# Transformer block: modulated layer norm, rotary attention, top-one expert layer

A Trainium2 kernel in raw Bass, and a series of changes to it. Each change is traced through the code, then its result is given.

`schedule` assigns named stages to steps for five engines, each engine walks its own list over `steps`, and semaphores order the engines against each other. Layer norm, query and key projection, rotation and a split into three bf16 parts prepare `qrows` and `krows` per batch, with batch 0 prepared at negative steps. Score tiles pass through `s_ps` for row maxima and part of the denominators, turned scores pass through `t_ps` for the exponentials, and value products gather in `o_ps`. Most other tensor-engine results share the bank `side`, where `side_full` counts fills and `side_read` counts reads. For each batch the top-one expert sum builds in `y_ps`, and `finish` weighs it, gates it and adds it to `xs`.

## The inputs

The reference program's inputs, by name, type and shape:

~~~text
L0_attn_x: float32 [4, 512, 128]
L0_attn_w_q: float32 [128, 128]
L0_attn_w_k: float32 [128, 128]
L0_attn_w_v: float32 [128, 128]
L0_attn_w_o: float32 [128, 128]
L0_ffn_router_w: float32 [8, 128]
L0_ffn_router_b: float32 [8]
L0_ffn_expert_w: float32 [8, 128, 128]
L0_ffn_expert_b: float32 [8, 128]
L0_c: float32 [4, 128]
L0_wmod: float32 [128, 768]
~~~

## The kernel

This version passes the check below.

~~~python
from contextlib import ExitStack
import concourse.bass as bass
from concourse import mybir
F32 = mybir.dt.float32
BF16 = mybir.dt.bfloat16
ALU = mybir.AluOpType
ACT = mybir.ActivationFunctionType
AX_X = mybir.AxisListType.X
B, S, D = 4, 512, 128
H, HD, E = 16, 8, 8
P = 128
NT = S // P
G = 4
UB = H // G
NU = B * UB
TU = G * NT
TILES = NU * TU
PARTS = 3
ROWS = PARTS * PARTS * HD
PAD = 96
MROW = 96
SLOT = 2 * HD
EPS = 1e-5
SUMMED = 2
BANKS = ((0,), (1,), (2, 3))
TB = G * len(BANKS)
TILE_ORDER = (0, 2, 1, 3)
ST_LAG = 26
PV_LAG = ST_LAG + TU + 1
PV_STEPS = 11
def first_query(j):
    return P * min(j, SUMMED)
def place(j, q):
    return (S - P) * j + q
def bank_step(s):
    n, i = divmod(s, NT)
    return n * len(BANKS) + i if i < len(BANKS) and 0 <= n < NU * G else None
def schedule():
    at = {e: {} for e in ("pe", "act", "dve", "pool", "sp")}
    def put(step, batch, part, **stage):
        for engine, name in stage.items():
            for one in ([name] if isinstance(name, str) else name):
                at[engine].setdefault(step, []).append((one, batch, part))
    period = TILES // B
    for b in range(B):
        r = period * (b - 1) + 9 if b else -40
        put(r - 3, b, 0, dve="ln_stats")
        put(r - 2, b, 0, pool="ln_scale")
        put(r, b, 0, act="ln_apply")
        put(r + 3, b, 0, pe="x_turn")
        put(r + 4, b, 0, act="h_make")
        for n, p in enumerate((5, 7, 13, 15)):
            if b:
                put(r + p, b, n, pe="project")
                put(r + p + 1, b, n, dve="rotate")
            else:
                put(r + (5, 6, 8, 8)[n], b, n, pe="project_first", dve="rotate_first")
        cutter = "pool" if b else "dve"
        for x, o in ((0, 9), (1, 17)) if b else ((0, 7), (1, 8)):
            put(r + o, b, x, **{cutter: "rope_add"})
            put(r + o + 1, b, x, act="part_one")
            put(r + o + 2, b, x, **{cutter: "rest_one"})
            put(r + o + 3, b, x, act="part_two")
            put(r + o + 4, b, x, **{cutter: "part_three"})
            o = o + 7 if b else o + 1
            for n, name in enumerate(LOADS):
                put(r + o + 2 * n, b, x, **{"pool" if (b, x) == (0, 1) and n < 2 else "sp": name})
        v = r + 37 if b else r + 17
        put(v, b, 0, pe="project_v")
        put(v + 1, b, 0, act="v_make")
    put(-42, 0, 0, dve="silu")
    put(-41, 0, 0, dve="modulation")
    put(-38, 0, 0, pe="gate_make")
    put(-36, 0, 1, pe="gate_make")
    for g in range(2):
        put(-20, 0, g, dve="gate")
    for u in range(NU):
        s = TU * (u + 1)
        put(s, u, 0, pool="max_split")
        put(s + 4, u, 0, pe="max_turn")
        put(s + 4, u, 0, act="max_copy")
        put(s + 4, u, 0, sp="max_load")
    for b in range(B):
        e = period * b
        for w in range(2):
            o = e + TU + PV_LAG + PV_STEPS + 2 * TU * w
            put(o, b, w, act="o_copy")
            put(o + 2, b, w, pe="o_turn")
            put(o + 3, b, w, dve="o_norm")
        o += 4
        put(o, b, 0, pe="n_turn")
        put(o + 1, b, 0, act="n_copy")
        put(o + 2, b, 0, pe="out_project")
        put(o + 3, b, 0, dve="residual")
        put(o + 4, b, 1, dve="ln_stats")
        put(o + 5, b, 1, pool="ln_scale")
        put(o + 7, b, 1, act="ln_apply")
        put(o + 12, b, 1, pe="x_turn")
        put(o + 13, b, 1, act="h_make")
        put(o + 14, b, 0, pe="route")
        put(o + 15, b, 0, act="route_copy")
        put(o + 16, b, 0, pe="route_turn")
        put(o + 17, b, 0, dve="logits")
        put(o + 18, b, 0, act="route_exp")
        put(o + 19, b, 0, dve="choose")
        put(o + 22, b, 0, pe="choice_turn")
        put(o + 23, b, 0, act="choice_copy")
        o = e + 2 * period
        for x, p in enumerate((2, 6, 10, 18, 26, 28, 30, 32)):
            put(o + p, b, x, pe="spread")
            put(o + p + 1, b, x, dve="mask")
            if x == 0:
                put(o + p, b, 0, pe="bias")
            else:
                put(o + p, b, x - 1, pe="expert")
        put(o + p + 2, b, E - 1, pe="expert")
        put(o + p + 3, b, 0, dve="finish", sp="store")
    return at
FILLS = ("x_turn", "project", "project_v", "max_turn", "o_turn", "n_turn", "out_project", "route",
         "route_turn", "choice_turn", "spread")
CUTS = ("rope_add", "rest_one", "part_three")
LOADS = ("load_one", "load_two", "load_three")
def fill_numbers(pe_stages):
    n, order = {}, 0
    for step in sorted(pe_stages):
        for stage in pe_stages[step]:
            if stage[0] in FILLS:
                n[stage] = order
                order += 1
    return n
def numbers(stages, name):
    n = {}
    for step in sorted(stages):
        for stage in stages[step]:
            if stage[0] == name:
                n[stage[1:]] = len(n)
    return n
def reuse(act_stages, fill):
    read_by = {"ln_apply": "x_turn", "o_copy": "o_turn"}
    before, free = None, {}
    for step in sorted(act_stages):
        for stage in act_stages[step]:
            if stage[0] in read_by:
                if before:
                    free[stage] = fill[before] + 1
                before = (read_by[stage[0]], *stage[1:])
    return free
def adaln_block(nc, x, cT, wmod, w_qk, w_v, w_o, rope, ident, identb, kpad, w_route, b_route, ranks,
                w_experts, b_experts, out):
    at = schedule()
    fill = fill_numbers(at["pe"])
    ln_no = numbers(at["act"], "ln_apply")
    xn_free = reuse(at["act"], fill)
    first, last = min(min(v) for v in at.values()), max(max(v) for v in at.values())
    steps = range(first, last + 1)
    with ExitStack() as ctx:
        def sb(name, shape, dt=F32):
            return ctx.enter_context(nc.sbuf_tensor(name, shape, dt))
        def psum(name):
            return ctx.enter_context(nc.psum_tensor(name, [P, 512], F32))
        def sem(name):
            return ctx.enter_context(nc.semaphore(name))
        ident_s = sb("ident_s", [P, P])
        identb_s = sb("identb_s", [P, P], BF16)
        rope_s = sb("rope_s", [P, 4, S])
        wqk_s = sb("wqk_s", [P, 4, P])
        wv_s = sb("wv_s", [P, P])
        wog = sb("wog", [P, B, P])
        wr_s = sb("wr_s", [P, 32])
        br_s = sb("br_s", [P, E])
        ranks_s = sb("ranks_s", [P, E])
        we_s = sb("we_s", [P, E, P])
        be_s = sb("be_s", [P, NT * P])
        ones_w = sb("ones_w", [P, 2, 32])
        minus_half = sb("minus_half", [P, NT])
        c_s = sb("c_s", [P, B])
        c_e = sb("c_e", [P, B])
        silu = sb("silu", [P, B])
        modc = sb("modc", [P, 4, B])
        gate = sb("gate", [P, B * D])
        xs = sb("xs", [P, B, NT, D])
        stats = sb("stats", [P, NT, 6])
        mv = sb("mv", [P, NT, 2])
        lnw = sb("lnw", [P, 3, NT])
        xn = sb("xn", [P, NT, D])
        osum = xn[:, :, :].rearrange("p j d -> p (j d)")
        hT = sb("hT", [P, 2, S])
        rot = sb("rot", [P, 2, S])
        qk = sb("qk", [P, S])
        part = sb("part", [P, 2, PARTS, S], BF16)
        qrows = sb("qrows", [P, 2, H * S], BF16)
        krows = sb("krows", [P, 2, H * S], BF16)
        vals = sb("vals", [P, 2, NT, H, 32])
        negmax = sb("negmax", [P, 2, TU])
        mrest = sb("mrest", [P, TU])
        mparts = sb("mparts", [P, 2, PARTS, TU], BF16)
        mturned = sb("mturned", [PARTS * TU, 2, P], BF16)
        probs = sb("probs", [P, 2, G, place(NT - 1, S)])
        wmod_s = probs[:, 1, 0, 0:6 * D]
        wo_s = probs[:, 1, 1, 0:P]
        upper = sb("upper", [P, G, S])
        dsum = sb("dsum", [P, 2, 2, NT, 8])
        den = sb("den", [P, NT, 8])
        rden = sb("rden", [P, NT, 8])
        on = sb("on", [P, NT, 2, 8, HD])
        onT = sb("onT", [P, S])
        gate_a = onT
        lgT = sb("lgT", [P, P])
        choiceT = lgT
        lg = sb("lg", [P, 4, NT, E])
        rsmall = sb("rsmall", [P, 4, NT])
        choice = sb("choice", [P, NT, 32])
        choiceb = sb("choiceb", [P, NT, E], BF16)
        hm = sb("hm", [P, 2, S])
        s_ps = [psum(f"s_ps{i}") for i in range(3)]
        t_ps = [psum(f"t_ps{i}") for i in range(2)]
        o_ps, y_ps, side = psum("o_ps"), psum("y_ps"), psum("side")
        sideb = side[:, :].bitcast(BF16)
        first_banks = (s_ps[0], s_ps[1], s_ps[2], t_ps[1])
        side4 = side[:, :].rearrange("p (j c) -> p j c", j=NT)
        in_x = [sem(f"in_x{b}") for b in range(B)]
        in_c, in_mod, in_ident, in_qk, in_rope, in_v = (
            sem(n) for n in ("in_c", "in_mod", "in_ident", "in_qk", "in_rope", "in_v"))
        in_wo, in_pad, in_moe = sem("in_wo"), sem("in_pad"), sem("in_moe")
        rows_in = [[sem(f"{n}rows_in{i}") for i in range(2)] for n in "qk"]
        early_k_in = sem("early_k_in")
        max_in = [sem(f"max_in{i}") for i in range(2)]
        stored = sem("stored")
        c_exp, silu_done, mod_made, modc_done, gate_done = (
            sem(n) for n in ("c_exp", "silu_done", "mod_made", "modc_done", "gate_done"))
        fixed_set = sem("fixed_set")
        ln_stats_done, ln_scaled, xn_done = sem("ln_stats_done"), sem("ln_scaled"), sem("xn_done")
        side_full, side_read = sem("side_full"), sem("side_read")
        roped, one_done, rest_done, two_done, three_done = (
            sem(n) for n in ("roped", "one_done", "rest_done", "two_done", "three_done"))
        s_full, max_done, max_parts = (sem(n) for n in ("s_full", "max_done", "max_parts"))
        t_full, exp_done, masked, upper_used, pv_done = (
            sem(n) for n in ("t_full", "exp_done", "masked", "upper_used", "pv_done"))
        o_copied = sem("o_copied")
        lg_done, lg_exp, chosen, weighed = (sem(n) for n in ("lg_done", "lg_exp", "chosen", "weighed"))
        first_made = sem("first_made")
        summed, dsum_set = sem("summed"), sem("dsum_set")
        experts_done, y_read, y_done = sem("experts_done"), sem("y_read"), sem("y_done")
        dve_chain, pool_chain = sem("dve_chain"), sem("pool_chain")
        def sums_to(n):
            return n // NT * SUMMED + sum(j < SUMMED for j in TILE_ORDER[:n % NT + 1])
        def unit(n):
            return n // TU, n % TU // NT, TILE_ORDER[n % NT]
        def diagonal(u, g):
            a = probs[:, u % 2, g, 0:P]
            return bass.AP(a.tensor, a.offset, [a.ap[0], [place(1, P) - place(0, 0), NT], [1, P]])
        def load(queue, b, xq, i):
            rows = (qrows, krows)[xq]
            queue.wait_ge((one_done, two_done, three_done)[i], 2 * b + xq + 1)
            if b >= 2:
                queue.wait_ge(t_full, TB * UB * (b - 1))
            for j in range(PARTS):
                r = HD * (PARTS * i + j if xq == 0 else PARTS * j + i)
                queue.dma_start(rows[r:r + HD, b % 2, :], part[:, xq, i, :]).then_inc(
                    early_k_in if (b, xq) == (0, 1) and i < 2 else rows_in[xq][b % 2], 16)
        def loaded(b, x):
            n = 16 * PARTS * PARTS * (b // 2 + 1)
            if x == 0 or b % 2:
                return [(rows_in[x][b % 2], n)]
            early = 16 * PARTS * 2
            return [(rows_in[x][0], n - early), (early_k_in, early)]
        def cut_buffers(b, x):
            return (upper[:, 0:2, :], upper[:, 2, :]) if b == 0 and x == 1 else (rot, qk[:, :])
        def cut(engine, name, b, x):
            turned, whole = cut_buffers(b, x)
            if name == "rope_add":
                if b:
                    engine.wait_ge(side_read, fill["project", b, 2 * x + 1] + 1)
                if b:
                    engine.wait_ge(three_done, 2 * b + x)
                engine.tensor_tensor(whole, turned[:, 0, :], turned[:, 1, :], ALU.add).then_inc(roped, 1)
                engine.wait_ge(roped, 2 * b + x + 1)
            if name == "rest_one":
                engine.wait_ge(one_done, 2 * b + x + 1)
                engine.tensor_tensor(whole, whole, part[:, x, 0, :], ALU.subtract).then_inc(rest_done, 1)
                engine.wait_ge(rest_done, 2 * b + x + 1)
            if name == "part_three":
                engine.wait_ge(two_done, 2 * b + x + 1)
                engine.tensor_tensor(part[:, x, 2, :], whole, part[:, x, 1, :],
                                     ALU.subtract).then_inc(three_done, 1)
        block = ctx.enter_context(nc.Block())
        @block.sync
        def _(sp):
            def token_rows(a, b):
                return a[b].rearrange("(j p) d -> p j d", p=P)
            sp.dma_start(xs[:, 0], token_rows(x, 0)).then_inc(in_x[0], 16)
            sp.dma_start(ident_s[:, :], ident).then_inc(in_ident, 16)
            sp.dma_start(identb_s[:, :], identb).then_inc(in_ident, 16)
            sp.dma_start(wqk_s[:, :, :], w_qk).then_inc(in_qk, 16)
            sp.dma_start(rope_s[:, :, :], rope).then_inc(in_rope, 16)
            sp.dma_start(wv_s[:, :], w_v).then_inc(in_v, 16)
            for i in range(2):
                sp.dma_start(qrows[ROWS:PAD, i, :], kpad[0:PAD - ROWS, :]).then_inc(in_pad, 16)
                sp.dma_start(krows[ROWS:MROW + PARTS, i, :], kpad).then_inc(in_pad, 16)
            sp.dma_start(wo_s, w_o).then_inc(in_wo, 16)
            for b in range(1, B):
                sp.dma_start(xs[:, b], token_rows(x, b)).then_inc(in_x[b], 16)
            for dst, src in ((wr_s[:, :], w_route), (br_s[:, :], b_route), (ranks_s[:, :], ranks),
                             (we_s[:, :, :], w_experts), (be_s[:, :], b_experts)):
                sp.dma_start(dst, src).then_inc(in_moe, 16)
            for s in steps:
                for name, b, p in at["sp"].get(s, []):
                    if name in LOADS:
                        load(sp, b, p, LOADS.index(name))
                    if name == "max_load":
                        sp.wait_ge(side_read, fill["max_turn", b, 0] + 1)
                        h = G * (b % UB)
                        sp.dma_start(qrows[MROW:MROW + PARTS, b // UB % 2, h * S:(h + G) * S],
                                     mturned[:, b % 2, :]).then_inc(max_in[b % 2], 16)
                    if name == "store":
                        sp.wait_ge(y_done, b + 1)
                        sp.dma_start(token_rows(out, b), xs[:, b]).then_inc(stored, 16)
            sp.wait_ge(stored, 16 * B)
        @block.tensor
        def _(pe):
            pe.wait_ge(silu_done, 1)
            pe.wait_ge(in_mod, 16)
            for n, j in enumerate((0, 1, 3, 4)):
                mm = pe.matmul(t_ps[0][:, n * B:(n + 1) * B], wmod_s[:, j * D:(j + 1) * D], silu[:, :],
                               start=(n == 0), stop=True, skip_group_check=True)
            mm.then_inc(mod_made, 1)
            def begin(stage):
                if fill[stage]:
                    pe.wait_ge(side_read, fill[stage])
            def turn(src, stage):
                for j in range(NT):
                    mm = pe.transpose(side[:, j * P:(j + 1) * P], src(j), ident_s[:, :])
                mm.then_inc(side_full, 1)
            def side_stage(stage):
                name, b, p = stage
                if name in FILLS:
                    begin(stage)
                if name == "x_turn":
                    pe.wait_ge(in_ident, 32)
                    for j in range(NT):
                        pe.wait_ge(xn_done, NT * ln_no[b, p] + j + 1)
                        mm = pe.transpose(side[:, j * P:(j + 1) * P], xn[:, j, :], ident_s[:, :])
                    mm.then_inc(side_full, 1)
                if name == "gate_make":
                    bank, j = ((o_ps, 2), (y_ps, 5))[p]
                    for i in range(B):
                        mm = pe.matmul(bank[:, i * D:(i + 1) * D], silu[:, i:i + 1].broadcast_to((P, P)),
                                       wmod_s[:, j * D:(j + 1) * D], start=(i == 0), stop=True,
                                       skip_group_check=True)
                    mm.then_inc(mod_made, 1)
                if name == "project_first":
                    pe.wait_ge(in_qk, 16)
                    pe.wait_ge(side_read, fill["x_turn", b, 0] + 1)
                    pe.matmul(first_banks[p][:, :], wqk_s[:, p, :], hT[:, 0, :], start=True,
                              stop=True).then_inc(first_made, 1)
                if name == "project":
                    pe.wait_ge(in_qk, 16)
                    if p == 0:
                        pe.wait_ge(side_read, fill["x_turn", b, 0] + 1)
                    pe.matmul(side[:, :], wqk_s[:, p, :], hT[:, 0, :], start=True, stop=True).then_inc(side_full, 1)
                if name == "project_v":
                    pe.wait_ge(in_v, 16)
                    for j in range(NT):
                        mm = pe.matmul(side[:, j * P:(j + 1) * P], hT[:, 0, j * P:(j + 1) * P], wv_s[:, :],
                                       start=(j == 0), stop=True, skip_group_check=True)
                    mm.then_inc(side_full, 1)
                if name == "max_turn":
                    pe.wait_ge(max_parts, b + 1)
                    pe.transpose(sideb[0:PARTS * TU, 0:P], mparts[:, b % 2].rearrange("p a t -> p (a t)"),
                                 identb_s[:, :]).then_inc(side_full, 1)
                if name == "o_turn":
                    pe.wait_ge(o_copied, 2 * b + p + 1)
                    turn(lambda j: osum[:, j * P:(j + 1) * P], stage)
                if name == "n_turn":
                    pe.wait_ge(side_read, fill["o_turn", b, 1] + 1)
                    turn(lambda j: on[:, j].rearrange("p w g d -> p (w g d)"), stage)
                if name == "out_project":
                    pe.wait_ge(side_read, fill["n_turn", b, 0] + 1)
                    pe.wait_ge(gate_done, 1)
                    for j in range(NT):
                        mm = pe.matmul(side[:, j * P:(j + 1) * P], onT[:, j * P:(j + 1) * P], wog[:, b, :],
                                       start=(j == 0), stop=True, skip_group_check=True)
                    mm.then_inc(side_full, 1)
                if name == "route":
                    pe.wait_ge(side_read, fill["x_turn", b, 1] + 1)
                    pe.wait_ge(in_moe, 80)
                    for j in range(NT):
                        mm = pe.matmul(side[32 * j:32 * j + 32, 0:P], wr_s[:, :], hT[:, 1, j * P:(j + 1) * P],
                                       start=True, stop=True)
                    mm.then_inc(side_full, 1)
                if name == "route_turn":
                    pe.wait_ge(side_read, fill["route", b, 0] + 1)
                    pe.transpose(side[:, 0:P], lgT[:, :], ident_s[:, :]).then_inc(side_full, 1)
                if name == "choice_turn":
                    pe.wait_ge(chosen, 2 * b + 2)
                    pe.transpose(side[:, 0:P], choice[:, :, :].rearrange("p j e -> p (j e)"),
                                 ident_s[:, :]).then_inc(side_full, 1)
                if name == "bias":
                    pe.wait_ge(side_read, fill["choice_turn", b, 0] + 1)
                    pe.wait_ge(gate_done, 2)
                    if b:
                        pe.wait_ge(y_read, b)
                    pe.matmul(y_ps[:, :], choiceT[:, :], be_s[:, :], start=True, stop=False, skip_group_check=True)
                if name == "spread":
                    for j in range(NT):
                        mm = pe.matmul(side[:, j * P:(j + 1) * P], choiceb[:, j, p:p + 1].broadcast_to((P, P)),
                                       identb_s[:, :], start=(j == 0), stop=True, skip_group_check=True)
                    mm.then_inc(side_full, 1)
                if name == "expert":
                    pe.wait_ge(side_read, fill["spread", b, p] + 1)
                    for j in range(NT):
                        mm = pe.matmul(y_ps[:, j * P:(j + 1) * P], hm[:, p % 2, j * P:(j + 1) * P], we_s[:, p, :],
                                       start=False, stop=(p == E - 1), skip_group_check=True)
                    mm.then_inc(experts_done, 1)
            def score(n):
                u, g, j = unit(n)
                b, h = u // UB, G * (u % UB) + g
                if n % (TILES // B) == 0:
                    pe.wait_ge(in_pad, 64)
                    for xq in range(2):
                        for semaphore, value in loaded(b, xq):
                            pe.wait_ge(semaphore, value)
                if n >= 3:
                    if unit(n - 3)[2] < SUMMED:
                        pe.wait_ge(summed, sums_to(n - 3))
                    else:
                        pe.wait_ge(max_done, n - 2)
                pe.matmul(s_ps[n % 3][:, :], qrows[0:PAD, b % 2, h * S + j * P:h * S + (j + 1) * P],
                          krows[0:PAD, b % 2, h * S:(h + 1) * S], start=True, stop=True).then_inc(s_full, 1)
            def score_turned(n):
                u, g, k = n // TB, n % TB // len(BANKS), n % len(BANKS)
                b, h = u // UB, G * (u % UB) + g
                if n % TB == 0:
                    pe.wait_ge(max_in[u % 2], 16 * (u // 2 + 1))
                if n >= 2:
                    pe.wait_ge(exp_done, n - 1)
                at_col = 0
                for j in BANKS[k]:
                    q = first_query(j)
                    mm = pe.matmul(t_ps[n % 2][:, at_col:at_col + S - q],
                                   krows[0:MROW + PARTS, b % 2, h * S + j * P:h * S + (j + 1) * P],
                                   qrows[0:MROW + PARTS, b % 2, h * S + q:(h + 1) * S],
                                   start=(at_col == 0), stop=True, skip_group_check=True)
                    at_col += S - q
                mm.then_inc(t_full, 1)
            after = [j for j in range(NT) if j * P > first_query(j)]
            kinds = [("upper", 0)] + [("values", j) for j in range(NT)] + [("after", j) for j in after]
            products = {i * (PV_STEPS - 1) // (len(kinds) - 1): kind for i, kind in enumerate(kinds)}
            def value_step(n):
                u, i = n // TU, n % TU
                b, w, r = u // UB, u % UB // 2, u % 2
                if i == 0:
                    pe.wait_ge(masked, G * (u + 1))
                    pe.wait_ge(fixed_set, 1)
                    pe.wait_ge(gate_done, 1)
                    if r == 0 and u >= 2:
                        pe.wait_ge(o_copied, u // 2)
                    if u % UB == 0:
                        pe.wait_ge(side_read, fill["project_v", b, 0] + 1)
                kind, j = products.get(i, (None, 0))
                for g in range(G):
                    rows = slice(32 * g, 32 * g + 32)
                    if kind == "upper":
                        mm = pe.matmul(o_ps[rows, :], ones_w[:, r, :], upper[:, g, :], start=(r == 0), stop=False,
                                       skip_group_check=True)
                        if g == G - 1:
                            mm.then_inc(upper_used, 1)
                    if kind == "after":
                        q = first_query(j)
                        mm = pe.matmul(o_ps[rows, q:j * P], ones_w[:, r, :],
                                       probs[:, u % 2, g, place(j, q):place(j, j * P)],
                                       start=False, stop=False, skip_group_check=True)
                    if kind == "values":
                        mm = pe.matmul(o_ps[rows, j * P:S], vals[:, b % 2, j, 8 * r + 4 * w + g, :],
                                       probs[:, u % 2, g, place(j, j * P):place(j, S)],
                                       start=False, stop=(j == NT - 1), skip_group_check=True)
                if i == max(products):
                    mm.then_inc(pv_done, 1)
            for s in steps:
                if 0 <= s < TILES:
                    score(s)
                n = bank_step(s - ST_LAG)
                if n is not None:
                    score_turned(n)
                if 0 <= s - PV_LAG < TILES:
                    value_step(s - PV_LAG)
                for stage in at["pe"].get(s, []):
                    side_stage(stage)
        @block.scalar
        def _(act):
            act.dma_start(c_s[:, :], cT).then_inc(in_c, 16)
            act.dma_start(wmod_s, wmod).then_inc(in_mod, 16)
            act.wait_ge(in_c, 16)
            act.activation(c_e[:, :], c_s[:, :], ACT.Exp, scale=-1.0).then_inc(c_exp, 1)
            def side_stage(stage):
                name, b, p = stage
                if name == "ln_apply":
                    n = ln_no[b, p]
                    act.wait_ge(ln_scaled, n + 1)
                    if stage in xn_free:
                        act.wait_ge(side_full, xn_free[stage])
                    for j in range(NT):
                        act.activation(xn[:, j, :], xs[:, b, j, :], ACT.Identity, bias=lnw[:, 2, j:j + 1],
                                       scale=lnw[:, 1, j:j + 1]).then_inc(xn_done, 1)
                if name == "h_make":
                    act.wait_ge(modc_done, 1)
                    act.wait_ge(side_full, fill["x_turn", b, p] + 1)
                    act.activation(hT[:, p, :], side[:, :], ACT.Identity, bias=modc[:, 2 * p, b:b + 1],
                                   scale=modc[:, 2 * p + 1, b:b + 1]).then_inc(side_read, 1)
                if name == "part_one":
                    act.wait_ge(roped, 2 * b + p + 1)
                    if b:
                        for semaphore, value in loaded(b - 1, p):
                            act.wait_ge(semaphore, value)
                    act.copy(part[:, p, 0, :], cut_buffers(b, p)[1]).then_inc(one_done, 1)
                if name == "part_two":
                    act.wait_ge(rest_done, 2 * b + p + 1)
                    act.copy(part[:, p, 1, :], cut_buffers(b, p)[1]).then_inc(two_done, 1)
                if name == "v_make":
                    act.wait_ge(side_full, fill["project_v", b, 0] + 1)
                    act.wait_ge(fixed_set, 1)
                    if b >= 2:
                        act.wait_ge(pv_done, UB * (b - 1))
                    src = side[:, :].rearrange("p (j r h d) -> p j r h d", j=NT, r=2, h=8)
                    for r in range(2):
                        last_op = act.copy(vals[:, b % 2, :, 8 * r:8 * r + 8, SLOT * r:SLOT * r + HD], src[:, :, r])
                    last_op.then_inc(side_read, 1)
                if name == "max_copy":
                    act.wait_ge(side_full, fill["max_turn", b, 0] + 1)
                    if b >= 2:
                        act.wait_ge(max_in[b % 2], 16 * (b // 2))
                    act.copy(mturned[:, b % 2, :], sideb[0:PARTS * TU, 0:P]).then_inc(side_read, 1)
                if name == "o_copy":
                    act.wait_ge(pv_done, UB * b + 2 * p + 2)
                    act.wait_ge(side_full, xn_free[stage])
                    act.copy(osum, o_ps[:, :]).then_inc(o_copied, 1)
                if name == "n_copy":
                    act.wait_ge(side_full, fill["n_turn", b, 0] + 1)
                    act.copy(onT[:, :], side[:, :]).then_inc(side_read, 1)
                if name == "route_copy":
                    act.wait_ge(side_full, fill["route", b, 0] + 1)
                    act.copy(lgT[:, :], side[:, 0:P]).then_inc(side_read, 1)
                if name == "route_exp":
                    act.wait_ge(lg_done, b + 1)
                    act.activation(lg[:, 2], lg[:, 1], ACT.Exp).then_inc(lg_exp, 1)
                if name == "choice_copy":
                    act.wait_ge(side_full, fill["choice_turn", b, 0] + 1)
                    act.copy(choiceT[:, :], side[:, 0:P]).then_inc(side_read, 1)
            def sum_tile(n):
                u, g, j = unit(n)
                act.wait_ge(max_done, n + 1)
                if n == 0:
                    act.wait_ge(dsum_set, 1)
                if u >= 2 * UB and n % TU == 0:
                    act.wait_ge(side_read, fill["o_turn", u // UB - 2, 1] + 1)
                later = s_ps[n % 3][:, (j + 1) * P:S]
                act.activation(later, later, ACT.Exp, bias=negmax[:, u % 2, NT * g + j:NT * g + j + 1],
                               accum_out=dsum[:, u // UB % 2, u % UB // 2, j, 2 * g + u % 2:2 * g + u % 2 + 1]
                               ).then_inc(summed, 1)
            def exponentials(n):
                u, g, k = n // TB, n % TB // len(BANKS), n % len(BANKS)
                act.wait_ge(t_full, n + 1)
                if n == TB:
                    act.wait_ge(gate_done, 1)
                if n % TB == 0 and u >= 2:
                    act.wait_ge(pv_done, u - 1)
                j, tiles = BANKS[k][0], len(BANKS[k])
                width = S - first_query(j)
                a = probs[:, u % 2, g, place(j, first_query(j)):place(j, S)]
                dst = bass.AP(a.tensor, a.offset, [a.ap[0], [place(1, 0), tiles], [1, width]])
                src = t_ps[n % 2][:, 0:width * tiles].rearrange("p (j q) -> p j q", j=tiles)
                act.activation(dst, src, ACT.Exp).then_inc(exp_done, 1)
            for s in steps:
                n = s - 1
                if 0 <= n < TILES and unit(n)[2] < SUMMED:
                    sum_tile(n)
                for stage in at["act"].get(s, []):
                    side_stage(stage)
                n = bank_step(s - ST_LAG)
                if n is not None:
                    exponentials(n)
        @block.vector
        def _(dve):
            chain = [0]
            def link(ins):
                chain[0] += 1
                ins.then_inc(dve_chain, 1)
                dve.wait_ge(dve_chain, chain[0])
            def side_stage(stage):
                name, b, p = stage
                if name == "silu":
                    dve.wait_ge(c_exp, 1)
                    link(dve.tensor_scalar(c_e[:, :], c_e[:, :], 1.0, None, ALU.add))
                    link(dve.reciprocal(c_e[:, :], c_e[:, :]))
                    dve.tensor_tensor(silu[:, :], c_s[:, :], c_e[:, :], ALU.mult).then_inc(silu_done, 1)
                if name == "modulation":
                    dve.wait_ge(mod_made, 1)
                    for n, one in enumerate((0.0, 1.0, 0.0, 1.0)):
                        ins = dve.tensor_scalar(modc[:, n, :], t_ps[0][:, n * B:(n + 1) * B], one, None, ALU.add)
                    ins.then_inc(modc_done, 1)
                if name == "gate":
                    dve.wait_ge(mod_made, p + 2)
                    g, made = ((gate_a, o_ps), (gate, y_ps))[p]
                    link(dve.tensor_scalar(hm[:, p, :], made[:, :], 0.0, 2.0, ALU.is_ge, ALU.mult))
                    link(dve.tensor_scalar(hm[:, p, :], hm[:, p, :], 1.0, None, ALU.subtract))
                    link(dve.tensor_tensor(g[:, :], made[:, :], hm[:, p, :], ALU.mult))
                    ins = dve.scalar_tensor_tensor(g[:, :], g[:, :], 0.25, hm[:, p, :], ALU.max, ALU.mult)
                    if p == 0:
                        link(ins)
                        dve.wait_ge(in_wo, 16)
                        ins = dve.tensor_tensor(wog[:, :, :], gate_a[:, :].rearrange("p (b d) -> p b d", b=B),
                                                wo_s.unsqueeze(1).broadcast_to((P, B, P)), ALU.mult)
                    ins.then_inc(gate_done, 1)
                    dve.wait_ge(gate_done, p + 1)
                if name == "rotate_first":
                    dve.wait_ge(in_rope, 16)
                    dve.wait_ge(first_made, p + 1)
                    link(dve.tensor_tensor(cut_buffers(0, p // 2)[0][:, p % 2, :], first_banks[p][:, :], rope_s[:, p, :], ALU.mult))
                if name in CUTS:
                    cut(dve, name, b, p)
                if name == "ln_stats":
                    n = ln_no[b, p]
                    if p == 0:
                        dve.wait_ge(in_x[b], 16)
                    for j in range(NT):
                        ins = dve.bn_stats(stats[:, j, :], xs[:, b, j, :])
                    link(ins)
                    if n:
                        dve.wait_ge(ln_scaled, n)
                    for j in range(NT):
                        ins = dve.bn_aggr(mv[:, j, :], stats[:, j, :])
                    ins.then_inc(ln_stats_done, 1)
                    dve.wait_ge(ln_stats_done, n + 1)
                if name == "rotate":
                    dve.wait_ge(in_rope, 16)
                    dve.wait_ge(side_full, fill["project", b, p] + 1)
                    if 2 * b + p // 2:
                        dve.wait_ge(roped, 2 * b + p // 2)
                    dve.tensor_tensor(rot[:, p % 2, :], side[:, :], rope_s[:, p, :],
                                      ALU.mult).then_inc(side_read, 1)
                if name == "o_norm":
                    dve.wait_ge(summed, sums_to(TU * (UB * b + 2 * p + 2) - 1))
                    dve.wait_ge(side_full, fill["o_turn", b, p] + 1)
                    v = side[:, :].rearrange("p (j g c) -> p j g c", j=NT, g=8)
                    if b and p == 0:
                        dve.wait_ge(side_full, fill["n_turn", b - 1, 0] + 1)
                    link(dve.tensor_tensor(den[:, :, :], v[:, :, :, HD], dsum[:, b % 2, p], ALU.add))
                    link(dve.reciprocal(rden[:, :, :], den[:, :, :]))
                    dve.tensor_tensor(on[:, :, p], v[:, :, :, 0:HD],
                                      rden[:, :, :].unsqueeze(3).broadcast_to((P, NT, 8, HD)),
                                      ALU.mult).then_inc(side_read, 1)
                if name == "residual":
                    dve.wait_ge(side_full, fill["out_project", b, 0] + 1)
                    dve.tensor_tensor(xs[:, b], side4, xs[:, b], ALU.add).then_inc(side_read, 1)
                    dve.wait_ge(side_read, fill["out_project", b, 0] + 1)
                if name == "logits":
                    dve.wait_ge(side_full, fill["route_turn", b, 0] + 1)
                    if b:
                        dve.wait_ge(lg_exp, b)
                    turned = side[:, 0:P].rearrange("p (j e) -> p j e", j=NT)
                    dve.tensor_tensor(lg[:, 0], turned[:, :, 0:E], br_s[:, :].unsqueeze(1).broadcast_to((P, NT, E)),
                                      ALU.add).then_inc(side_read, 1)
                    dve.wait_ge(side_read, fill["route_turn", b, 0] + 1)
                    link(dve.tensor_reduce(rsmall[:, 0, :], lg[:, 0], AX_X, ALU.max))
                    dve.tensor_tensor(lg[:, 1], lg[:, 0], rsmall[:, 0, :].unsqueeze(2).broadcast_to((P, NT, E)),
                                      ALU.subtract).then_inc(lg_done, 1)
                if name == "choose":
                    dve.wait_ge(lg_done, b + 1)
                    link(dve.tensor_scalar(lg[:, 3], lg[:, 1], 0.0, None, ALU.is_ge))
                    link(dve.tensor_tensor(lg[:, 3], lg[:, 3], ranks_s[:, :].unsqueeze(1).broadcast_to((P, NT, E)),
                                           ALU.mult))
                    link(dve.tensor_reduce(rsmall[:, 1, :], lg[:, 3], AX_X, ALU.min))
                    if b:
                        dve.wait_ge(experts_done, E * b)
                    dve.tensor_tensor(choice[:, :, 0:E], lg[:, 3],
                                      rsmall[:, 1, :].unsqueeze(2).broadcast_to((P, NT, E)),
                                      ALU.is_equal).then_inc(chosen, 1)
                    dve.wait_ge(chosen, 2 * b + 1)
                    dve.tensor_copy(choiceb[:, :, :], choice[:, :, 0:E]).then_inc(chosen, 1)
                    dve.wait_ge(lg_exp, b + 1)
                    link(dve.tensor_reduce(rsmall[:, 2, :], lg[:, 2], AX_X, ALU.add))
                    link(dve.reciprocal(rsmall[:, 3, :], rsmall[:, 2, :]))
                if name == "mask":
                    dve.wait_ge(side_full, fill["spread", b, p] + 1)
                    if E * b + p >= 2:
                        dve.wait_ge(experts_done, E * b + p - 1)
                    dve.tensor_tensor(hm[:, p % 2, :], side[:, :], hT[:, 1, :], ALU.mult).then_inc(side_read, 1)
                if name == "finish":
                    dve.wait_ge(experts_done, E * (b + 1))
                    for j in range(NT):
                        ins = dve.scalar_tensor_tensor(hm[:, 0, j * P:(j + 1) * P], y_ps[:, j * P:(j + 1) * P],
                                                       rsmall[:, 3, j:j + 1], gate[:, b * D:(b + 1) * D],
                                                       ALU.mult, ALU.mult)
                    ins.then_inc(y_read, 1)
                    dve.wait_ge(y_read, b + 1)
                    dve.tensor_tensor(xs[:, b], hm[:, 0, :].rearrange("p (j d) -> p j d", j=NT), xs[:, b],
                                      ALU.add).then_inc(y_done, 1)
            def maximum(n):
                u, g, j = unit(n)
                i = NT * g + j
                dve.wait_ge(s_full, n + 1)
                if n % TU == 0 and u >= 2:
                    dve.wait_ge(max_parts, u - 1)
                dve.tensor_reduce(negmax[:, u % 2, i:i + 1], s_ps[n % 3][:, :], AX_X, ALU.max,
                                  negate=True).then_inc(max_done, 1)
            dve.memset(dsum[:, :, :, :, :], 0.0).then_inc(dsum_set, 1)
            link(dve.memset(choice[:, :, :], 0.0))
            for s in steps:
                for stage in at["dve"].get(s, []):
                    side_stage(stage)
                if 0 <= s < TILES:
                    maximum(s)
        @block.gpsimd
        def _(pool):
            chain = [0]
            def link(ins):
                chain[0] += 1
                ins.then_inc(pool_chain, 1)
                pool.wait_ge(pool_chain, chain[0])
            def fixed():
                link(pool.memset(minus_half[:, :], -0.5))
            def fixed_values():
                pool.memset(ones_w[:, :, :], 0.0)
                link(pool.memset(vals[:, :, :, :, :], 0.0))
                for r in range(2):
                    at_ones = slice(SLOT * r + HD, SLOT * r + 2 * HD)
                    pool.memset(ones_w[:, r, at_ones], 1.0)
                    for i in range(2):
                        ins = pool.memset(vals[:, i, :, 8 * r:8 * r + 8, at_ones], 1.0)
                ins.then_inc(fixed_set, 1)
            def side_stage(stage):
                name, b, p = stage
                if name == "ln_scale":
                    n = ln_no[b, p]
                    pool.wait_ge(ln_stats_done, n + 1)
                    if n:
                        pool.wait_ge(xn_done, NT * n)
                    link(pool.tensor_scalar(lnw[:, 0, :], mv[:, :, 1], EPS, 1.0, ALU.add, ALU.mult))
                    link(pool.tensor_tensor(lnw[:, 1, :], lnw[:, 0, :], minus_half[:, :], ALU.pow))
                    link(pool.tensor_tensor(lnw[:, 2, :], mv[:, :, 0], lnw[:, 1, :], ALU.mult))
                    pool.tensor_scalar(lnw[:, 2, :], lnw[:, 2, :], -1.0, 0.0, ALU.mult, ALU.add).then_inc(ln_scaled, 1)
                if name in CUTS:
                    cut(pool, name, b, p)
                if name in LOADS:
                    load(pool, b, p, LOADS.index(name))
                if name == "max_split":
                    m = mparts[:, b % 2]
                    pool.wait_ge(max_done, TU * (b + 1))
                    if b >= 2:
                        pool.wait_ge(side_full, fill["max_turn", b - 2, 0] + 1)
                    link(pool.tensor_scalar(m[:, 0, :], negmax[:, b % 2, :], 1.0, 0.0, ALU.mult, ALU.add))
                    link(pool.tensor_tensor(mrest[:, :], negmax[:, b % 2, :], m[:, 0, :], ALU.subtract))
                    link(pool.tensor_scalar(m[:, 1, :], mrest[:, :], 1.0, 0.0, ALU.mult, ALU.add))
                    pool.tensor_tensor(m[:, 2, :], mrest[:, :], m[:, 1, :], ALU.subtract).then_inc(max_parts, 1)
            def mask(u, g):
                pool.wait_ge(exp_done, TB * u + len(BANKS) * (g + 1))
                if u and g == 0:
                    pool.wait_ge(upper_used, u)
                d = diagonal(u, g)
                link(pool.affine_select(out=upper[:, g, :].rearrange("p (j q) -> p j q", j=NT), in_=d,
                                        compare_op=ALU.is_ge, fill=0.0, base=-1, pattern=[[0, NT], [-1, P]],
                                        channel_multiplier=1))
                pool.affine_select(out=d, in_=d, compare_op=ALU.is_ge, fill=0.0, base=0,
                                   pattern=[[0, NT], [1, P]], channel_multiplier=-1).then_inc(masked, 1)
            fixed()
            fixed_values()
            for s in steps:
                n = s - ST_LAG
                if 0 <= n < TILES and n % NT == NT - 1:
                    mask(n // TU, n % TU // NT)
                for stage in at["pool"].get(s, []):
                    side_stage(stage)
def kernel(L0_attn_x, L0_attn_w_q, L0_attn_w_k, L0_attn_w_v, L0_attn_w_o, L0_ffn_router_w, L0_ffn_router_b,
           L0_ffn_expert_w, L0_ffn_expert_b, L0_c, L0_wmod):
    import numpy as np
    import concourse.bacc as bacc
    from concourse.bass_utils import run_bass_kernel_spmd
    bf16 = mybir.dt.np(mybir.dt.bfloat16)
    def by_dim(w, swap):
        t = np.asarray(w).reshape(H, HD, D).transpose(2, 1, 0)
        return (t[:, [1, 0, 3, 2, 5, 4, 7, 6]] if swap else t).reshape(D, D)
    w_qk = np.stack([by_dim(L0_attn_w_q, 0), by_dim(L0_attn_w_q, 1), by_dim(L0_attn_w_k, 0),
                     by_dim(L0_attn_w_k, 1)], axis=1)
    w_v = np.asarray(L0_attn_w_v).reshape(2, 2, G, HD, D).transpose(4, 1, 0, 2, 3).reshape(D, D)
    w_o = np.asarray(L0_attn_w_o).T.reshape(2, 2, G, HD, D).transpose(0, 2, 1, 3, 4).reshape(D, D)
    w_route = np.zeros((D, 32), np.float32)
    w_route[:, :E] = np.asarray(L0_ffn_router_w).T
    b_experts = np.zeros((NT, 32, NT, D), np.float32)
    for j in range(NT):
        b_experts[j, :E, j] = np.asarray(L0_ffn_expert_b)
    half = np.arange(HD // 2, dtype=np.float32)
    freq = np.float32(10000.0) ** (-(half * np.float32(2.0) / np.float32(HD)))
    angle = (np.arange(S, dtype=np.float32)[:, None] * freq[None, :]).astype(np.float32)
    cos, sin = np.cos(angle).astype(np.float32), np.sin(angle).astype(np.float32)
    rope = np.zeros((HD, H, 4, S), np.float32)
    for d in range(HD):
        signed = sin[:, d // 2] if d % 2 else -sin[:, d // 2]
        for n, table in enumerate((cos[:, d // 2], signed)):
            rope[d, :, n] = table / np.sqrt(np.float32(HD))
            rope[d, :, 2 + n] = table
    kpad = np.zeros((MROW + PARTS - ROWS, H * S), bf16)
    kpad[MROW - ROWS:] = 1
    arrays = {
        "x": L0_attn_x, "cT": np.asarray(L0_c).T, "wmod": L0_wmod, "w_qk": w_qk, "w_v": w_v, "w_o": w_o,
        "rope": rope.reshape(P, 4, S), "ident": np.eye(P, dtype=np.float32), "identb": np.eye(P).astype(bf16),
        "kpad": kpad, "w_route": w_route,
        "b_route": np.broadcast_to(np.asarray(L0_ffn_router_b), (P, E)),
        "ranks": np.broadcast_to(np.arange(E, dtype=np.float32) - E, (P, E)),
        "w_experts": np.asarray(L0_ffn_expert_w).transpose(2, 0, 1),
        "b_experts": b_experts.reshape(P, NT * D),
    }
    nc = bacc.Bacc("TRN2", target_bir_lowering=False, num_devices=1)
    held, args = {}, []
    for name, a in arrays.items():
        a = np.ascontiguousarray(a)
        held[f"in_{name}"] = a
        args.append(nc.dram_tensor(f"in_{name}", a.shape, mybir.dt.from_np(a.dtype), kind="ExternalInput").ap())
    args.append(nc.dram_tensor("out_0", (B, S, D), F32, kind="ExternalOutput").ap())
    adaln_block(nc, *args)
    r = run_bass_kernel_spmd(nc, [held], core_ids=[0])
    return r.results[0]["out_0"]
~~~

## The check

Each version is built for the chip and then run in the instruction-level simulator with its race detector on. The run must end, and the outputs must be finite and agree with the reference within bounds. A version can fail by a data race (a PSUM bank conflict among them), a semaphore race, a deadlock, NaN or inf, wrong values, a read of memory that it has not written, or a refusal by the build. The simulator fills memory that was never written with NaN and refuses most reads of bytes that still belong to an earlier tile.

## Change 1, to the kernel above

~~~diff
--- before.py
+++ after.py
@@ -54,17 +54,18 @@
                 put(r + p, b, n, pe="project")
                 put(r + p + 1, b, n, dve="rotate")
             else:
-                put(r + (5, 6, 8, 8)[n], b, n, pe="project_first", dve="rotate_first")
+                put(r + 5, b, n, pe="project_first", dve="rotate_first")
         cutter = "pool" if b else "dve"
-        for x, o in ((0, 9), (1, 17)) if b else ((0, 7), (1, 8)):
+        for x, o in ((0, 9), (1, 17 if b else 9)):
             put(r + o, b, x, **{cutter: "rope_add"})
             put(r + o + 1, b, x, act="part_one")
             put(r + o + 2, b, x, **{cutter: "rest_one"})
             put(r + o + 3, b, x, act="part_two")
             put(r + o + 4, b, x, **{cutter: "part_three"})
             o = o + 7 if b else o + 1
+            queue = "sp" if b or x == 0 else "pool"
             for n, name in enumerate(LOADS):
-                put(r + o + 2 * n, b, x, **{"pool" if (b, x) == (0, 1) and n < 2 else "sp": name})
+                put(r + o + 2 * n, b, x, **{queue: name})
         v = r + 37 if b else r + 17
         put(v, b, 0, pe="project_v")
         put(v + 1, b, 0, act="v_make")
@@ -105,6 +106,7 @@
         put(o + 19, b, 0, dve="choose")
         put(o + 22, b, 0, pe="choice_turn")
         put(o + 23, b, 0, act="choice_copy")
+        put(o + 24, b, 0, pe="bias")
         o = e + 2 * period
         for x, p in enumerate((2, 6, 10, 18, 26, 28, 30, 32)):
             put(o + p, b, x, pe="spread")
@@ -223,7 +225,7 @@
             sem(n) for n in ("in_c", "in_mod", "in_ident", "in_qk", "in_rope", "in_v"))
         in_wo, in_pad, in_moe = sem("in_wo"), sem("in_pad"), sem("in_moe")
         rows_in = [[sem(f"{n}rows_in{i}") for i in range(2)] for n in "qk"]
-        early_k_in = sem("early_k_in")
+        first_k_in = sem("first_k_in")
         max_in = [sem(f"max_in{i}") for i in range(2)]
         stored = sem("stored")
         c_exp, silu_done, mod_made, modc_done, gate_done = (
@@ -256,14 +258,11 @@
                 queue.wait_ge(t_full, TB * UB * (b - 1))
             for j in range(PARTS):
                 r = HD * (PARTS * i + j if xq == 0 else PARTS * j + i)
-                queue.dma_start(rows[r:r + HD, b % 2, :], part[:, xq, i, :]).then_inc(
-                    early_k_in if (b, xq) == (0, 1) and i < 2 else rows_in[xq][b % 2], 16)
+                queue.dma_start(rows[r:r + HD, b % 2, :], part[:, xq, i, :]).then_inc(loaded(b, xq)[0], 16)
         def loaded(b, x):
-            n = 16 * PARTS * PARTS * (b // 2 + 1)
-            if x == 0 or b % 2:
-                return [(rows_in[x][b % 2], n)]
-            early = 16 * PARTS * 2
-            return [(rows_in[x][0], n - early), (early_k_in, early)]
+            if (b, x) == (0, 1):
+                return first_k_in, 16 * PARTS * PARTS
+            return rows_in[x][b % 2], 16 * PARTS * PARTS * (b // 2 + (1 if x == 0 or b % 2 else 0))
         def cut_buffers(b, x):
             return (upper[:, 0:2, :], upper[:, 2, :]) if b == 0 and x == 1 else (rot, qk[:, :])
         def cut(engine, name, b, x):
@@ -418,8 +417,7 @@
                 if n % (TILES // B) == 0:
                     pe.wait_ge(in_pad, 64)
                     for xq in range(2):
-                        for semaphore, value in loaded(b, xq):
-                            pe.wait_ge(semaphore, value)
+                        pe.wait_ge(*loaded(b, xq))
                 if n >= 3:
                     if unit(n - 3)[2] < SUMMED:
                         pe.wait_ge(summed, sums_to(n - 3))
@@ -510,8 +508,7 @@
                 if name == "part_one":
                     act.wait_ge(roped, 2 * b + p + 1)
                     if b:
-                        for semaphore, value in loaded(b - 1, p):
-                            act.wait_ge(semaphore, value)
+                        act.wait_ge(*loaded(b - 1, p))
                     act.copy(part[:, p, 0, :], cut_buffers(b, p)[1]).then_inc(one_done, 1)
                 if name == "part_two":
                     act.wait_ge(rest_done, 2 * b + p + 1)
~~~

The change puts all four batch-0 `project_first` stages in one step, starts both batch-0 cuts together, moves all batch-0 key loads to the gpsimd queue under `first_k_in`, and adds a `bias` stage after `choice_copy`. Two things are to be checked: whether every `loaded(b, x)` value equals the increments its semaphore has received by then, and whether `y_ps` holds the bias exactly once before the first `expert`.

One `load` issues three DMAs of 16, and three loads run per batch and side, which gives 9 × 16 = 144. Batch-0 keys count on `first_k_in`, and `loaded(0, 1)` asks for 144. `rows_in[0][0]` takes queries of batches 0 and 2, asked as 144 and 288. `rows_in[1][0]` now takes keys of batch 2 alone, asked as 144 × (1 + 0). `rows_in[x][1]` takes batches 1 and 3, asked as 144 and 288. Batch 2 loads only after `t_full` reaches 48, when batch 0 has been consumed. Every value equals its increments. The batch-0 `rotate_first` stages at -35 stand ahead of both `rope_add` stages at -31 in the vector queue, and each `link` waits for its product, so the cuts that now share steps read finished products.

With o = 64b + 106, `put(o + 24, b, 0, pe="bias")` lands on step 64b + 130, and so does the `bias` of the spread loop. The list there is `bias`, `spread`, `bias`. Both matmuls read the same `choiceT` and `be_s` with `start=True` over all of `y_ps`. The Trainium skill's PSUM page says such a matmul clears the written bits and overwrites, so the second replaces the first. `expert` 0 follows at 64b + 134 and adds to one bias.

Verdict: it passes the check.

Result: the version passed the check.

## Change 2, to the kernel above

~~~diff
--- before.py
+++ after.py
@@ -54,9 +54,9 @@
                 put(r + p, b, n, pe="project")
                 put(r + p + 1, b, n, dve="rotate")
             else:
-                put(r + (5, 6, 8, 8)[n], b, n, pe="project_first", dve="rotate_first")
+                put(r + 5 + 2 * n, b, n, pe="project_first", dve="rotate_first")
         cutter = "pool" if b else "dve"
-        for x, o in ((0, 9), (1, 17)) if b else ((0, 7), (1, 8)):
+        for x, o in ((0, 9), (1, 17 if b else 10)):
             put(r + o, b, x, **{cutter: "rope_add"})
             put(r + o + 1, b, x, act="part_one")
             put(r + o + 2, b, x, **{cutter: "rest_one"})
~~~

The change spaces the four batch-0 `project_first` and `rotate_first` stages two steps apart and starts the batch-0 query and key cuts at offsets 9 and 10. Two things are to be checked: whether both halves of `rot` are written before the query `rope_add` reads them, and whether `upper[:, 0:2, :]` is fully written before the key `rope_add` reads it.

For batch 0, r is -40. `put(r + 5 + 2 * n, ...)` places the four `rotate_first` stages at steps -35, -33, -31 and -29. Stages 0 and 1 write `rot[:, 0, :]` and `rot[:, 1, :]`, and each `link` waits for its product. The query `rope_add` is at r + 9 = -31, behind both in the vector queue. The query half holds.

The key `rope_add` is at r + 10 = -30. `cut_buffers(0, 1)` gives it `upper[:, 0:2, :]`, whose row 0 is written by stage 2 at -31 and row 1 by stage 3 at -29. At b = 0 `cut` puts no wait in front of `rope_add`; it only follows queue order. The vector engine therefore reads `turned[:, 1, :]`, which is `upper[:, 1, :]`, one step before that row's product exists.

The only other writer of `upper[:, 1, :]` is `mask` on gpsimd, from step 33 on and after `exp_done`. The row has never been written when the addition reads it, and on a chip the keys would be built from leftover bytes.

Verdict: it reads memory that it has not written, or goes out of bounds.

Result: the version read memory that it had not written, or went out of bounds.

~~~text
RuntimeError: Attempt to read data for sbuf tensor upper (id: 41) accessed memory that's uninitialized
~~~

## Change 3, on top of change 1

~~~diff
--- before.py
+++ after.py
@@ -111,9 +111,7 @@
         for x, p in enumerate((2, 6, 10, 18, 26, 28, 30, 32)):
             put(o + p, b, x, pe="spread")
             put(o + p + 1, b, x, dve="mask")
-            if x == 0:
-                put(o + p, b, 0, pe="bias")
-            else:
+            if x:
                 put(o + p, b, x - 1, pe="expert")
         put(o + p + 2, b, E - 1, pe="expert")
         put(o + p + 3, b, 0, dve="finish", sp="store")
@@ -731,7 +729,7 @@
                     n = ln_no[b, p]
                     pool.wait_ge(ln_stats_done, n + 1)
                     if n:
-                        pool.wait_ge(xn_done, NT * n)
+                        pool.wait_ge(xn_done, n)
                     link(pool.tensor_scalar(lnw[:, 0, :], mv[:, :, 1], EPS, 1.0, ALU.add, ALU.mult))
                     link(pool.tensor_tensor(lnw[:, 1, :], lnw[:, 0, :], minus_half[:, :], ALU.pow))
                     link(pool.tensor_tensor(lnw[:, 2, :], mv[:, :, 0], lnw[:, 1, :], ALU.mult))
~~~

The change removes the `bias` stage from the spread loop, keeping the one after `choice_copy`, and makes `ln_scale` wait for `n` rather than `NT * n` on `xn_done`. Two things are to be checked: whether all four `ln_apply` activations have read `lnw` before the next `ln_scale` rewrites it, and whether the kept `bias` opens `y_ps` before its batch's first `expert` and after the preceding `finish` reads.

Each `ln_apply` adds four to `xn_done`, so `pool.wait_ge(xn_done, n)` alone no longer covers the preceding four activations. `ln_scale` also waits `ln_stats_done` at n + 1. The `ln_apply` steps are -40, 9, 73, 113, 137, 177, 241, 305, and `ln_stats` 1 to 7 run on the vector engine at 6, 70, 110, 134, 174, 238, 302. Between each pair the vector queue holds `rotate_first` at -35, `rotate` from 15, `rotate` from 79, `logits` at 123, `rotate` from 143, then `logits` at 187 and 251. Each waits for a tensor-engine product queued behind the preceding `x_turn`, which itself waited for `xn_done` at NT × (n - 1) + 4 = NT × n. All four reads of `lnw` precede the rewrite.

The kept `bias` stands at step 64b + 130, and `expert` 0 follows on the same queue at 64b + 134. It waits for `choice_copy` through `side_read` and for `y_read` at b, which the preceding `finish` at 64b + 99 supplies. With `start=True` it opens the whole bank, once per batch.

Verdict: it passes the check.

Result: the version passed the check.

## Change 4, on top of change 1

~~~diff
--- before.py
+++ after.py
@@ -54,9 +54,9 @@
                 put(r + p, b, n, pe="project")
                 put(r + p + 1, b, n, dve="rotate")
             else:
-                put(r + 5, b, n, pe="project_first", dve="rotate_first")
+                put(r + (5, 6, 8, 8)[n], b, n, pe="project_first", dve="rotate_first")
         cutter = "pool" if b else "dve"
-        for x, o in ((0, 9), (1, 17 if b else 9)):
+        for x, o in ((0, 9), (1, 17)) if b else ((0, 7), (1, 8)):
             put(r + o, b, x, **{cutter: "rope_add"})
             put(r + o + 1, b, x, act="part_one")
             put(r + o + 2, b, x, **{cutter: "rest_one"})
@@ -106,7 +106,6 @@
         put(o + 19, b, 0, dve="choose")
         put(o + 22, b, 0, pe="choice_turn")
         put(o + 23, b, 0, act="choice_copy")
-        put(o + 24, b, 0, pe="bias")
         o = e + 2 * period
         for x, p in enumerate((2, 6, 10, 18, 26, 28, 30, 32)):
             put(o + p, b, x, pe="spread")
~~~

The change returns the batch-0 `project_first`, `rotate_first` and cut stages to staggered steps, and drops the `bias` stage after `choice_copy`, keeping the one in the spread loop. Two things are to be checked: whether `rotate_first` has filled both halves of `upper[:, 0:2, :]` before the key `rope_add` reads them, and whether the kept `bias` writes `y_ps` before the first `expert` of its batch.

With r = -40, `rotate_first` falls at -35, -34, -32 and -32. The query `rope_add` is at r + 7 = -33, behind stages 0 and 1, which fill `rot`. The key `rope_add` is at r + 8 = -32. The loop over `n` calls `put` before the loop over cuts does, so the vector list at -32 reads stage 2, stage 3, `rope_add`. Those two stages write `upper[:, 0, :]` and `upper[:, 1, :]`, and `link` waits for each. Their waits on `first_made` at 3 and 4 are met by `project_first`, which uses separate banks and depends on no vector stage later than `modulation` at -41. Both rows are complete before they are added.

In the spread loop o is 64b + 128. At x = 0 the tensor list of step 64b + 130 gets `spread` and then `bias`, and `expert` 0 is put at 64b + 134. The `bias` matmul has `start=True` over all of `y_ps` and waits for `choice_copy` and for `y_read` at b. It precedes the batch's first `start=False` matmul on one queue, so each batch starts from its own bias.

Verdict: it passes the check.

Result: the version passed the check.

## Change 5, on top of change 1

~~~diff
--- before.py
+++ after.py
@@ -106,7 +106,6 @@
         put(o + 19, b, 0, dve="choose")
         put(o + 22, b, 0, pe="choice_turn")
         put(o + 23, b, 0, act="choice_copy")
-        put(o + 24, b, 0, pe="bias")
         o = e + 2 * period
         for x, p in enumerate((2, 6, 10, 18, 26, 28, 30, 32)):
             put(o + p, b, x, pe="spread")
@@ -498,8 +497,9 @@
                     if stage in xn_free:
                         act.wait_ge(side_full, xn_free[stage])
                     for j in range(NT):
-                        act.activation(xn[:, j, :], xs[:, b, j, :], ACT.Identity, bias=lnw[:, 2, j:j + 1],
-                                       scale=lnw[:, 1, j:j + 1]).then_inc(xn_done, 1)
+                        last_op = act.activation(xn[:, j, :], xs[:, b, j, :], ACT.Identity,
+                                                 bias=lnw[:, 2, j:j + 1], scale=lnw[:, 1, j:j + 1])
+                    last_op.then_inc(xn_done, 1)
                 if name == "h_make":
                     act.wait_ge(modc_done, 1)
                     act.wait_ge(side_full, fill["x_turn", b, p] + 1)
~~~

The change drops the `bias` stage after `choice_copy`, keeping the one in the spread loop, and has `ln_apply` increment `xn_done` once, on its last activation. Two things are to be checked: whether the kept `bias` opens `y_ps` before the first `expert` of its batch, and whether `xn_done` reaches each value that `x_turn` and `ln_scale` wait for.

The kept `bias` is put at step 64b + 130 of the tensor queue, and `expert` 0 is put at 64b + 134. It has `start=True` and waits for `y_read` at b, so the place is ordered in the queue.

`ln_apply` now issues four activations with one increment, so the first one leaves `xn_done` at 1. `x_turn` of batch 0, at step -37 with `ln_no` 0, waits for `NT * ln_no[b, p] + j + 1`, which is 1, 2, 3, 4. The wait at j = 0 passes and the wait for 2 does not. Behind it the last transpose, which raises `side_full`, is never reached. On the scalar queue `h_make` at step -36 waits for `side_full` at 1 and finds 0. The next `ln_apply`, the only source of a second increment, is at step 9 behind `h_make`. The circle is closed.

A second fault is `ln_scale` 1, which waits for 4. Its `ln_stats` lies behind `rotate_first`, which needs `project_first` from behind the stuck `x_turn`, so `x_turn` is met first.

Verdict: it deadlocks.

Result: the version deadlocked.

~~~text
DeadlockException: Deadlock detected!
simulate(): machine quiescent with 33 timeline(s) still parked — deadlock:
  core 0 I-224: parked on DeviceAcquire { device: Engine { engine: PE, component: WAIT_STAGE }, role: OTHER, parts: DeviceParts { mask: 65535, mode: 0 } }
  core 0 I-224: parked on SemWait { wait: SyncWait { sync_type: semaphore, id: 129, ant_name: Some("xn_done"), wait_mode: sem_ge_imm, wait_value: Some(2), wait_reg: None }, receive_overhead_ns: 29 }
  core 0 I-226: parked on DeviceAcquire { device: Engine { engine: PE, component: WAIT_STAGE }, role: OTHER, parts: DeviceParts { mask: 65535, mode: 0 } }
  core 0 I-228: parked on DeviceAcquire { device: Engine { engine: PE, component: WAIT_STAGE }, role: OTHER, parts: DeviceParts { mask: 65535, mode: 0 } }
[cut]
~~~

## Change 6, to the kernel above

~~~diff
--- before.py
+++ after.py
@@ -109,9 +109,7 @@
         for x, p in enumerate((2, 6, 10, 18, 26, 28, 30, 32)):
             put(o + p, b, x, pe="spread")
             put(o + p + 1, b, x, dve="mask")
-            if x == 0:
-                put(o + p, b, 0, pe="bias")
-            else:
+            if x:
                 put(o + p, b, x - 1, pe="expert")
         put(o + p + 2, b, E - 1, pe="expert")
         put(o + p + 3, b, 0, dve="finish", sp="store")
~~~

The change removes the `put` of the `bias` stage from the spread loop in `schedule` and keeps the `expert` puts at their steps. Two things are to be checked: whether a matmul with `start=True` opens `y_ps` for each batch before its first `expert` accumulates there, and whether the tensor engine waits for `y_read` before it writes `y_ps` for the next batch.

After this edit no `put` names `bias`, so its branch in the tensor engine's `side_stage` is never entered. The remaining writers of `y_ps` are `gate_make` with p = 1 at step -36, whose four matmuls use `start=(i == 0)`, and `expert`, which uses `start=False` throughout. `gate_make` leaves the written bits set on all 512 columns and 128 partitions. The Trainium skill's PSUM page states that a matmul without the first flag adds where the bit is set, and that vector accesses do not clear bits. Batch 0 therefore adds its experts onto the gate product of `silu` and `wmod_s`, and batches 1 to 3 add onto everything left before them. The term from `be_s` is absent as well. `finish` scales these sums into `xs`, so the output is wrong, and batch 3 carries the most.

The tensor engine's wait on `y_read` stood only in `bias`. `expert` 0 still waits for `side_read` from `mask` 0 at vector step 64b + 131, which lies behind the preceding `finish` at 64b + 99 and its own `y_read` wait. That order holds; the values do not.

Verdict: it gives wrong values.

Result: the version gave wrong values.

~~~text
output 0 (4, 512, 128): relative error 2.052e-01 (under 2e-2 is asked for); farthest at (3, 357, 88): -2.445510149002075 for -0.5261332988739014
~~~

## Change 7, on top of change 1

~~~diff
--- before.py
+++ after.py
@@ -106,7 +106,6 @@
         put(o + 19, b, 0, dve="choose")
         put(o + 22, b, 0, pe="choice_turn")
         put(o + 23, b, 0, act="choice_copy")
-        put(o + 24, b, 0, pe="bias")
         o = e + 2 * period
         for x, p in enumerate((2, 6, 10, 18, 26, 28, 30, 32)):
             put(o + p, b, x, pe="spread")
~~~

The change drops the `bias` stage scheduled after `choice_copy` and keeps the one put beside the first `spread` of each batch. Two things are to be checked: whether the kept `bias` opens `y_ps` before its batch's first `expert` and after the preceding `finish` has read it, and whether `choiceT`, which shares `lgT`, holds that batch's choices when `bias` reads it.

In the spread loop o is 64b + 128, so at x = 0 the tensor list of step 64b + 130 gets `spread` and then `bias`; `expert` 0 is put at 64b + 134. `bias` writes all of `y_ps` with `start=True`, and each `expert` adds with `start=False`. Before that, `pe.wait_ge(y_read, b)` needs one increment from each of b `finish` stages, placed on the last of their four reads. For batch 0 `gate_done` at 2 covers the gate's read of the bank. The bank is opened once per batch, after its readers.

`choiceT` is `lgT`. `route_copy` writes it at 64b + 121 and `choice_copy` at 64b + 129. `bias` waits for `side_read` at `fill["choice_turn", b, 0] + 1`, the count that `choice_copy` brings. The next writer is `route_copy` of batch b + 1, which waits for `side_full` from `route`, queued on the tensor engine behind this `bias`. The Trainium skill's TensorE page states that matmuls complete in program order. `bias` reads its own batch's choices.

Verdict: it passes the check.

Result: the version passed the check.
